# A change to a kernel

A Trainium2 kernel in Tile. Each change is traced through the code before it is run; then its result is given, and at the end why.

## The inputs

From the reference program:

~~~python
kernel_name = 'mk_adj_seq_d1_adj_256_870abe'
def setup_inputs(seed: int = 0):
    np.random.seed(seed)
    _w = jnp.asarray
    def _rec_inputs():
        import jax
        import jax.numpy as jnp
        _gk = jax.random.key(seed)
        x = -9.806e-05 + 1 * jax.random.normal(jax.random.fold_in(_gk, 1), (16, 1024, 256), jnp.float32)
        _a = jax.random.bernoulli(jax.random.fold_in(_gk, 2), 0.00390625, (1024, 1024))
        _a = jnp.logical_or(_a, jnp.swapaxes(_a, -1, -2))
        _a = jnp.logical_or(_a, jnp.eye(1024, dtype=bool))
        _af = _a.astype(jnp.float32)
        _af = _af * jax.random.uniform(jax.random.fold_in(_gk, 3), (1024, 1024), jnp.float32, 0.05, 0.189921)
        adj = _af
        return x, adj
    x, adj = _rec_inputs()
    def _L0_gnn_setup():
        import jax, jax.numpy as jnp
        import numpy as np
        B, C, D = (16, 128, 256)
        key = jax.random.key(seed)
        ks = jax.random.split(key, 12)
        s = 0.05
        return {'h_t': jax.random.normal(ks[0], (B, C, D), jnp.float32), 'A_a': jax.random.normal(ks[1], (C, C), jnp.float32) * s, 'A_m': jax.random.normal(ks[2], (C, C), jnp.float32) * s, 'W1': jax.random.normal(ks[3], (2 * D, D), jnp.float32) * s, 'b1': jax.random.normal(ks[4], (D,), jnp.float32) * s, 'W2': jax.random.normal(ks[5], (D, 1), jnp.float32) * s, 'b2': jax.random.normal(ks[6], (1,), jnp.float32) * s, 'Wa': jax.random.normal(ks[7], (D, D), jnp.float32) * s, 'ba': jax.random.normal(ks[8], (D,), jnp.float32) * s, 'Wm': jax.random.normal(ks[9], (D, D), jnp.float32) * s, 'bm': jax.random.normal(ks[10], (D,), jnp.float32) * s, 'beta1': jnp.float32(1.0), 'beta2': jnp.float32(1.0), 'beta3': jnp.float32(1.0)}
    _L0_gnn_all = _L0_gnn_setup()
    _L0_gnn_in = {k: v for k, v in _L0_gnn_all.items() if k in ('W1', 'b1', 'W2', 'b2', 'Wa', 'ba', 'Wm', 'bm', 'beta1', 'beta2', 'beta3', )}
    del _L0_gnn_all
    return {
        "x": x,
        "adj": adj,
        "L0_gnn_W1": _L0_gnn_in["W1"],
        "L0_gnn_b1": _L0_gnn_in["b1"],
        "L0_gnn_W2": _L0_gnn_in["W2"],
        "L0_gnn_b2": _L0_gnn_in["b2"],
        "L0_gnn_Wa": _L0_gnn_in["Wa"],
        "L0_gnn_ba": _L0_gnn_in["ba"],
        "L0_gnn_Wm": _L0_gnn_in["Wm"],
        "L0_gnn_bm": _L0_gnn_in["bm"],
        "L0_gnn_beta1": _L0_gnn_in["beta1"],
        "L0_gnn_beta2": _L0_gnn_in["beta2"],
        "L0_gnn_beta3": _L0_gnn_in["beta3"],
    }
~~~

## The kernel

This version passes the check below.

~~~python
from contextlib import ExitStack
import concourse.bass as bass
import concourse.tile as tile
from concourse import bass_isa, mybir
from concourse._compat import with_exitstack
FP = mybir.dt.float32
FR = mybir.dt.float32r
I32 = mybir.dt.int32
AF = mybir.ActivationFunctionType
ALU = mybir.AluOpType
AX = mybir.AxisListType
P = 128
@with_exitstack
def kernel_body(
    ctx: ExitStack,
    tc: tile.TileContext,
    x: bass.AP,
    xT: bass.AP,
    adj: bass.AP,
    adjT: bass.AP,
    W1: bass.AP,
    b1: bass.AP,
    W2: bass.AP,
    b2: bass.AP,
    Wa: bass.AP,
    ba: bass.AP,
    Wm: bass.AP,
    bm: bass.AP,
    beta1: bass.AP,
    beta2: bass.AP,
    beta3: bass.AP,
    out: bass.AP,
):
    nc = tc.nc
    B, N, D = x.shape
    NT = N // P
    DC = D // P
    GB = 4
    NG = B // GB
    GD = GB * D
    W = 64
    NW = P // W
    TW = 5
    E = TW * P
    S = 24
    U = W // 2
    Q = 4
    V = W // Q
    QUARTERS = [[0], [0, 1], [1, 2], [2, 3], [3]]
    RC = 5 + S
    BIG = float(N * N)
    assert D == 256 and DC == 2 and NW == 2 and S % 8 == 0 and TW == Q + 1
    const = ctx.enter_context(tc.tile_pool(name="const", bufs=1))
    dram = ctx.enter_context(tc.tile_pool(name="dram", bufs=1, space=bass.MemoryType.DRAM))
    table = [dram.tile([N, 2 * GD], FP, name=f"table{g}") for g in range(NG)]
    adj_flat = adjT.rearrange("v (u one) -> (v u) one", one=1)
    x_rows = x.rearrange("b n d -> n b d")
    xT_rows = xT.rearrange("b (c p) n -> p (b c) n", p=P)
    def load_rows(src, n, name, engine=nc.scalar):
        t = const.tile([P, n], FP, name=name)
        engine.dma_start(t, bass.AP(tensor=src.tensor, offset=src.offset, ap=[[0, P], [1, n]]))
        return t
    def load_weights(src, name, engine=nc.scalar):
        t = const.tile([P, DC, D], FP, name=name)
        engine.dma_start(t, src.rearrange("(c p) k -> p c k", p=P))
        return t
    w_u = load_weights(W1[0:D], "w_u")
    b1_b = load_rows(b1, D, "b1_b")
    w_v = load_weights(W1[D:2 * D], "w_v")
    w2_b = load_rows(W2, D, "w2_b")
    b2_b = load_rows(b2, 1, "b2_b")
    def fixed(shape, name, dt=FP):
        return const.tile(shape, dt, name=name)
    ones = fixed([P, 2], "ones")
    nc.vector.memset(ones[:, 0:1], 1.0)
    nc.vector.memset(ones[:, 1:2], -1.0)
    ukey = fixed([P, N], "ukey")
    nc.vector.tensor_tensor_scan(ukey, ones[:, 0:1].to_broadcast([P, N]), ones[:, 1:2].to_broadcast([P, N]),
                                 float(N + 1), ALU.mult, ALU.add)
    upto = fixed([P, E], "upto")
    nc.vector.tensor_scalar(upto, ukey[:, :E], -1.0, float(N), ALU.mult, ALU.add)
    rows32 = fixed([P, 32], "rows32")
    nc.vector.transpose(rows32, upto[:, :32])
    row = rows32[:, 0:1]
    for q in range(1, P // 32):
        sl = slice(32 * q, 32 * q + 32)
        nc.vector.tensor_scalar(row[sl], row[sl], float(32 * q), None, ALU.add)
    late = fixed([P, 1], "late")
    nc.vector.tensor_scalar(late, row, float(W), None, ALU.is_ge)
    soon = fixed([P, 1], "soon")
    nc.vector.tensor_scalar(soon, row, float(W), None, ALU.is_lt)
    MID = TW // 2
    inw = fixed([P, 1], "inw")
    nc.vector.scalar_tensor_tensor(inw, late, -float(W), row, ALU.mult, ALU.add)
    from_q = fixed([P, NW * Q + 1], "from_q")
    nc.vector.tensor_scalar(from_q, upto[:, :NW * Q + 1], float(V), row, ALU.mult, ALU.is_le)
    hv = fixed([P, NW, Q, 1], "hv")
    nc.vector.tensor_tensor(hv.rearrange("p w q one -> p (w q one)"), from_q[:, :-1], from_q[:, 1:], ALU.subtract)
    mine = fixed([P, Q], "mine")
    nc.vector.tensor_tensor(mine, hv[:, 0, :, 0], hv[:, 1, :, 0], ALU.add)
    upper = fixed([P, 1], "upper")
    nc.vector.tensor_scalar(upper, inw, float(U), None, ALU.is_ge)
    since = fixed([P, 1], "since")
    nc.vector.scalar_tensor_tensor(since, upper, 2.0, mine[:, 1:2], ALU.mult, ALU.add)
    nc.vector.tensor_tensor(since, since, mine[:, 3:4], ALU.add)
    nc.vector.tensor_scalar(since, since, float(P), None, ALU.mult)
    until = fixed([P, 1], "until")
    nc.vector.tensor_scalar(until, since, float(2 * P), None, ALU.add)
    base = fixed([P, 1], "base")
    nc.vector.tensor_scalar(base, upper, float(E), None, ALU.mult)
    low_ = fixed([P, 1], "low_")
    nc.vector.tensor_scalar(low_, mine[:, 1:2], float(P), None, ALU.mult)
    second_ = fixed([P, 1], "second_")
    nc.vector.tensor_scalar(second_, mine[:, 2:3], float(P), None, ALU.mult)
    high_ = fixed([P, 1], "high_")
    nc.vector.tensor_scalar(high_, second_, -1.0, float(E), ALU.mult, ALU.add)
    sums = fixed([P, 4, NW, Q, V], "sums")
    ahead = sums[:, 0].rearrange("p w q v -> p (w q) v")
    same = hv.rearrange("p w q one -> p (w q) one").to_broadcast([P, NW * Q, V])
    nc.vector.memset(sums[:, 1:], 0.0)
    nc.vector.tensor_scalar(ahead, upto[:, :P].rearrange("p (q v) -> p q v", v=V), row, None, ALU.is_gt)
    nc.vector.tensor_tensor(ahead, ahead, same, ALU.mult)
    def of(q, n=1):
        return hv[:, :, q:q + n, :].to_broadcast([P, NW, n, V])
    nc.vector.tensor_tensor(sums[:, 0, :, 2:, :], sums[:, 0, :, 2:, :], of(2, 2), ALU.subtract)
    nc.vector.tensor_copy(sums[:, 1, :, 1:2, :], of(0))
    nc.vector.tensor_scalar(sums[:, 1, :, 2:3, :], of(3), -1.0, None, ALU.mult)
    nc.vector.tensor_copy(sums[:, 2, :, 2:3, :], of(1))
    nc.vector.tensor_tensor(sums[:, 3, :, 2:3, :], of(0), of(1), ALU.add)
    slot_of = fixed([P, NW, TW], "slot_of")
    for w in range(NW):
        nc.vector.tensor_scalar(slot_of[:, w, :], upto[:, :TW], float(P), row, ALU.mult, ALU.add)
    ident = fixed([P, P], "ident")
    nc.vector.tensor_scalar(ident, upto[:, :P], row, None, ALU.is_equal)
    place = upto[:, :W].rearrange("p (q v) -> p q v", v=V)
    slot, nth = upto, upto[:, :S]
    unit = fixed([P, P], "unit", FR)
    nc.vector.tensor_scalar(unit, upto[:, :P], 0.0, None, ALU.is_ge)
    edge = fixed([P, 1], "edge")
    nc.vector.tensor_scalar(edge, inw, 0.0, None, ALU.is_equal)
    def spread(parts, v):
        nc.vector.tensor_copy(parts, v)
        nc.vector.tensor_tensor(parts[W:], v[W:], parts[W:].bitcast(FP), ALU.subtract)
        nc.vector.tensor_scalar(parts, parts.bitcast(FP), edge, None, ALU.mult)
    b1_p = fixed([P, D], "b1_p", FR)
    bias_p = fixed([P, D], "bias_p", FR)
    uidx = const.tile([P, NT * NW, TW], I32, name="uidx")
    vidx = const.tile([P, NT * NW, TW], I32, name="vidx")
    val = const.tile([P, NT * NW, TW], FP, name="val")
    onehot = const.tile([P, NT * NW, 2 * Q, V], mybir.dt.bfloat16, name="onehot")
    whose = const.tile([P, NT * NW, E], mybir.dt.uint8, name="whose")
    thr = const.tile([P, NT], FP, name="thr")
    rest = const.tile([P, NT], FP, name="rest")
    nc.gpsimd.memset(val, 0.0)
    turns = const.tile([P, NT + 1], I32, name="turns")
    main = ctx.enter_context(ExitStack())
    gat = main.enter_context(tc.tile_pool(name="gat", bufs=1))
    one = main.enter_context(tc.tile_pool(name="one", bufs=1))
    big = main.enter_context(tc.tile_pool(name="big", bufs=2))
    hts = main.enter_context(tc.tile_pool(name="hts", bufs=NT // 2 + 1))
    hta = main.enter_context(tc.tile_pool(name="hta", bufs=3))
    wk = main.enter_context(tc.tile_pool(name="wk", bufs=3))
    psc = main.enter_context(tc.tile_pool(name="psc", bufs=2, space=bass.MemoryType.PSUM))
    psa = main.enter_context(tc.tile_pool(name="psa", bufs=1, space=bass.MemoryType.PSUM))
    psm = main.enter_context(tc.tile_pool(name="psm", bufs=2, space=bass.MemoryType.PSUM))
    def small(name):
        return psm.tile([P, 512], FP, name="misc")
    def aside(vt):
        return psc.tile([P, GD], FP, name="pc") if vt < EARLY - 1 else small("pl")
    NF = 5
    EARLY = 4
    fetched = []
    for i in range(NF):
        fetched.append(gat.tile([P, 2 * GD], FP, name=f"fetched{i}"))
    def lists(vt):
        fine = vt >= EARLY
        key = fetched[vt + 1][:, :N] if vt < EARLY else big.tile([P, N], FP, name="key", bufs=1)
        (nc.sync if 2 <= vt < EARLY else nc.gpsimd).dma_start(key, adjT[vt * P:(vt + 1) * P, :])
        yield
        R = wk.tile([P, RC], FP, name="R", bufs=4)
        top = R[:, 5:5 + S]
        count = wk.tile([P, 1], FP, name="count", bufs=4)
        unread = one.tile([P, N], mybir.dt.uint8, name="unread")
        if fine:
            nc.vector.scalar_tensor_tensor(key[:, :N // 2], key[:, :N // 2], 0.0, ukey[:, :N // 2],
                                           ALU.not_equal, ALU.mult)
            yield
        rest_ = slice(N // 2 if fine else 0, N)
        nc.vector.scalar_tensor_tensor(key[:, rest_], key[:, rest_], 0.0, ukey[:, rest_], ALU.not_equal, ALU.mult)
        nc.scalar.activation(unread, key, AF.Sign, accum_out=count)
        yield
        cand = wk.tile([P, N // P, 8], FP, name="cand", bufs=2)
        for c in range(N // P):
            nc.vector.max(cand[:, c, :], key[:, c * P:(c + 1) * P])
            if fine and c == N // P // 2 - 1:
                yield
        yield
        cut = wk.tile([P, 1], FP, name="cut", bufs=2)
        nc.vector.tensor_reduce(cut, cand[:, :, 7], AX.X, ALU.max)
        keys = cand.rearrange("p c e -> p (c e)")
        nc.vector.scalar_tensor_tensor(keys, keys, cut, keys, ALU.is_ge, ALU.mult)
        for s in range(0, S, 8):
            nc.vector.max(top[:, s:s + 8], keys)
            if s + 8 < S:
                nc.vector.scalar_tensor_tensor(keys, keys, top[:, s + 7:s + 8], keys, ALU.is_lt, ALU.mult)
            if fine and s == 8:
                yield
        used = wk.tile([P, S], FP, name="used", bufs=4)
        nc.vector.tensor_scalar(used, top, 0.0, None, ALU.is_gt, ALU.add, accum_out=R[:, 0:1])
        nc.vector.tensor_scalar(R[:, 2:3], row, float(N), float(vt * P * N), ALU.mult, ALU.add)
        nc.vector.memset(R[:, 3:4], 1.0)
        nc.vector.tensor_copy(R[:, 4:5], inw)
        yield
        pw = aside(vt)
        for i in range(4):
            nc.tensor.matmul(pw[:, i:i + 1], sums[:, i].rearrange("p w q v -> p (w q v)"), R[:, 0:1],
                             start=True, stop=True)
        yield
        first = R[:, 1:2]
        from_ = wk.tile([P, 1], FP, name="from", bufs=4)
        nc.vector.tensor_scalar(from_, pw[:, 1:2], base, low_, ALU.add, ALU.max)
        nc.vector.scalar_tensor_tensor(first, from_, high_, pw[:, 0:1], ALU.min, ALU.add)
        nc.vector.tensor_scalar(from_, pw[:, 2:3], second_, since, ALU.add, ALU.max)
        nc.vector.tensor_tensor(from_, pw[:, 3:4], from_, ALU.max)
        held = wk.tile([P, 1], FP, name="held", bufs=4)
        nc.vector.tensor_scalar(held, first, -1.0, until, ALU.mult, ALU.add)
        nc.vector.tensor_scalar(held, held, 0.0, R[:, 0:1], ALU.max, ALU.min)
        nc.vector.scalar_tensor_tensor(held, first, from_, held, ALU.is_ge, ALU.mult)
        nc.vector.tensor_tensor(R[:, 0:1], held, first, ALU.add)
        nc.vector.tensor_tensor(rest[:, vt:vt + 1], count, held, ALU.subtract)
        yield
        mark = big.tile([P, E], FP, name="made", bufs=1)
        nc.vector.tensor_scalar(mark, slot, R[:, 0:1], None, ALU.is_lt)
        none = wk.tile([P, 1], FP, name="none", bufs=4)
        nc.vector.tensor_scalar(none, held, 0.0, float(N + 1), ALU.is_equal, ALU.mult)
        nc.vector.tensor_scalar(held, held, -1.0, None, ALU.add)
        nc.vector.scalar_tensor_tensor(mark, slot, first, mark, ALU.is_ge, ALU.mult)
        last = wk.tile([P, 1], FP, name="last", bufs=4)
        nc.vector.scalar_tensor_tensor(used, nth, held, top, ALU.is_equal, ALU.mult, accum_out=last)
        nc.vector.tensor_tensor(thr[:, vt:vt + 1], last, none, ALU.add)
        if fine:
            yield
        RR = wk.tile([P, NW, RC], FP, name="RR", bufs=2)
        few = wk.tile([P, E], mybir.dt.uint8, name="few", bufs=2)
        nc.scalar.copy(few, mark)
        for w, mine in enumerate((soon, late)):
            nc.vector.tensor_scalar(RR[:, w, :], R, mine, None, ALU.mult)
        yield
        for w in range(NW):
            for h in range(2):
                (nc.gpsimd if vt < EARLY else nc.scalar).dma_start(whose[h * W:(h + 1) * W, vt * NW + w, :], few[w * W:(w + 1) * W])
        pe = aside(vt)
        for j in range(TW):
            nc.tensor.matmul(pe[:, j * NW * RC:(j + 1) * NW * RC], mark[:, j * P:(j + 1) * P],
                             RR.rearrange("p w r -> p (w r)"), start=True, stop=True)
        M = NW * TW
        L = wk.tile([P, M, RC], FP, name="L", bufs=2)
        nc.scalar.copy(L.rearrange("p (w j) r -> p w j r", w=NW),
                       pe[:, :M * RC].rearrange("p (j w r) -> p w j r", w=NW, r=RC))
        yield
        s_of = wk.tile([P, M], FP, name="s_of", bufs=2)
        nc.vector.tensor_tensor(s_of, slot_of.rearrange("p w j -> p (w j)"), L[:, :, 1], ALU.subtract)
        eq = wk.tile([P, M, S], FP, name="eq", bufs=1)
        nc.vector.tensor_tensor(eq, nth.unsqueeze(1).to_broadcast([P, M, S]),
                                s_of.unsqueeze(2).to_broadcast([P, M, S]), ALU.is_equal)
        if fine:
            yield
        nc.vector.tensor_tensor(eq, eq, L[:, :, 5:], ALU.mult)
        k_of = wk.tile([P, M], FP, name="k_of", bufs=2)
        nc.vector.tensor_reduce(k_of, eq, AX.X, ALU.add)
        if fine:
            yield
        sl = slice(vt * NW, (vt + 1) * NW)
        nc.vector.tensor_scalar(uidx[:, sl].rearrange("p w j -> p (w j)"), k_of, -1.0, float(N), ALU.mult, ALU.add)
        nc.vector.tensor_tensor(k_of, L[:, :, 2], k_of, ALU.subtract)
        nc.vector.scalar_tensor_tensor(k_of, L[:, :, 3], -BIG, k_of, ALU.mult, ALU.add)
        nc.vector.tensor_scalar(vidx[:, sl].rearrange("p w j -> p (w j)"), k_of, BIG + N, None, ALU.add)
        wanted.extend((i, j) for i in range(vt * NW, (vt + 1) * NW) for j in range(TW))
        yield
        col = L.rearrange("p (w j) r -> p w j r", w=NW)
        for i in range(2):
            nc.vector.tensor_tensor(
                onehot[:, sl].rearrange("p w (q i) v -> p w q i v", i=2)[:, :, :, i, :],
                place.unsqueeze(1).to_broadcast([P, NW, Q, V]),
                col[:, :, i:i + Q, 4:5].to_broadcast([P, NW, Q, V]), ALU.is_equal)
    wanted = []
    def fetch_val(n):
        for i, j in wanted[:n]:
            nc.gpsimd.indirect_dma_start(
                out=val[:, i, j:j + 1], out_offset=None, in_=adj_flat,
                in_offset=bass.IndirectOffsetOnAxis(ap=vidx[:, i, j:j + 1], axis=0),
                bounds_check=N * N - 1, oob_is_err=False)
        del wanted[:n]
    longest = const.tile([P, NT], FP, name="longest")
    def count_rest():
        most = const.tile([P, 1], FP, name="most")
        nc.vector.tensor_reduce(most, longest, AX.X, ALU.max)
        nc.vector.tensor_copy(turns[:, :NT], longest)
        nc.vector.tensor_copy(turns[:, NT:], most)
    due = {}
    def after(step, f):
        due.setdefault(step, []).append(f)
    FIRST = 6
    order = [(g, vt) for some in (range(FIRST), range(FIRST, NT)) for g in range(2) for vt in some]
    again = [(g, vt) for g, vt in order if vt >= FIRST]
    order += [(g, vt) for g in range(2, NG) for vt in range(NT)]
    hTs, begun = {}, set()
    alone = [(NG - 1, vt) for vt in range(2, 5)]
    def load_hT(k, apart=False):
        g, nt = k
        blocks = [k]
        if k in begun or k in alone:
            t = hta.tile([P, GB, DC, P], FP, name="hT_")
        else:
            t = hts.tile([P, GB, DC, 2 * P], FP, name="hT")
            if nt + 1 < NT:
                blocks.append((g, nt + 1))
        n = P * len(blocks)
        for c in range(0, n, P) if apart else (0,):
            m = P if apart else n
            nc.sync.dma_start(t.rearrange("p b c n -> p (b c) n")[:, :, c:c + m],
                              xT_rows[:, g * GB * DC:(g + 1) * GB * DC, nt * P + c:nt * P + c + m])
        for i, k in enumerate(blocks):
            hTs[k] = t[:, :, :, i * P:(i + 1) * P]
            begun.add(k)
    def copy_h(k, engine=nc.scalar):
        g, nt = k
        engine.dma_start(table[g][nt * P:(nt + 1) * P, GD:].rearrange("n (b d) -> n b d", b=GB),
                            x_rows[nt * P:(nt + 1) * P, g * GB:(g + 1) * GB, :])
    def half_product(p, hT, wt, h, begun):
        for bb in range(2):
            for i in range(DC):
                nc.tensor.matmul(p[:, bb * D:(bb + 1) * D], hT[:, 2 * h + bb, i, :], wt[:, i, :],
                                 start=(i == 0 and not begun), stop=(i == DC - 1), skip_group_check=begun)
    def add_row(p, parts):
        nc.tensor.matmul(p, unit, parts.unsqueeze(1).to_broadcast([P, 2, D]),
                         start=True, stop=False, skip_group_check=True)
    def rows(k, tab=None):
        g, nt = k
        tab = big.tile([P, GD], FP, name="tab") if tab is None else tab
        for h in range(2):
            step = yield
            c = slice(2 * h * D, (2 * h + 2) * D)
            p = small("p")
            half_product(p, hTs[k], w_u, h, False)
            nc.scalar.copy(tab[:, c], p)
            if h == 1 and k in again:
                del hTs[k]
        after(step + 1, lambda: nc.sync.dma_start(table[g][nt * P:(nt + 1) * P, :GD], tab))
    cuts = {}
    def halves(k):
        X = cuts[k] = big.tile([P, NW, GD], FR, name="X")
        low = one.tile([P, GD], FP, name="low")
        for h in range(2):
            step = yield
            c = slice(2 * h * D, (2 * h + 2) * D)
            p = small("p")
            add_row(p, b1_p)
            half_product(p, hTs[order[k]], w_v, h, True)
            nc.scalar.copy(X[:, 0, c], p)
            nc.scalar.copy(low[:, c], p)
        after(step + (2 if k else 1), lambda: nc.vector.tensor_tensor(low, low, X[:, 0, :].bitcast(FP), ALU.subtract))
        yield
        nc.scalar.copy(X[W:, 1, :], X[W:, 0, :].bitcast(FP))
        for w in range(NW):
            yield
            nc.scalar.copy(X[(1 - w) * W:(2 - w) * W, w, :], low[w * W:(w + 1) * W])
    engines = mybir.EngineType
    main.enter_context(tc.manual_schedule(
        engines={engines.PE, engines.DVE, engines.Activation, engines.Pool, engines.SP}))
    def do(step):
        for f in due.pop(step, ()):
            f()
    def go(gen, step):
        try:
            gen.send(step)
        except StopIteration:
            pass
    T = TW * NW
    BS = NG * NT
    def where(n):
        k, s = divmod(n, T)
        w, j = divmod(s, TW)
        return k, *order[k], w, j
    def fetch(n):
        k, g, vt, w, j = where(n)
        nc.gpsimd.indirect_dma_start(
            out=fetched[n % NF], out_offset=None, in_=table[g],
            in_offset=bass.IndirectOffsetOnAxis(ap=uidx[:, vt * NW + w, j:j + 1], axis=0),
            bounds_check=N - 1, oob_is_err=False)
    made = [lists(vt) for vt in range(NT)]
    turn = [(g, vt) for g in range(2) for vt in (*range(FIRST, NT), *range(FIRST))]
    tabs = [fetched[0][:, :GD], *(f[:, GD:] for f in fetched)]
    for i in range(NT):
        if i < 2:
            next(made[i])
        if i % 2 == 0:
            load_hT(turn[i], i == 0)
        if i in (5, 7):
            next(made[i // 2])
    COPIES = 2
    for i in range(COPIES):
        copy_h(turn[i], nc.sync)
    script = ("r 0 0", "r r 0", "r 1", "0 r 1 1", "0 0 r r", "1 r 0 2 2", "r r 0 0 v 2", "1 1 r r",
              "2 r 1 r", "2 2 r r 1 1 h", "2 h 3 3", "2 2 h 3", "f h h 3", "3 3")
    m = 0
    piece = None
    parts = halves(0)
    for t, turns_ in enumerate(script):
        step = t - 100
        do(step)
        for c in turns_.split():
            if c == "r":
                if m % 2 == 0:
                    piece = rows(turn[m // 2], tabs[m // 2] if m // 2 < len(tabs) else None)
                    next(piece)
                go(piece, step)
                if m % 2 == 0 and m // 2 + COPIES < NT:
                    copy_h(turn[m // 2 + COPIES], nc.sync)
                m += 1
            elif c == "h":
                go(parts, step)
            elif c == "v":
                fetch_val(T)
                spread(b1_p, b1_b)
                next(parts)
            elif c == "f":
                for n in range(NF):
                    fetch(n)
            else:
                next(made[int(c)], None)
    do(len(script) - 100)
    def scale_late():
        nc.vector.tensor_scalar(ba_b, ba_b, be2, None, ALU.mult)
        nc.vector.scalar_tensor_tensor(bias, bias, be3, ba_b, ALU.mult, ALU.add)
        spread(bias_p, bias)
        nc.vector.tensor_scalar(w_a, w_a, be2, None, ALU.mult)
        nc.vector.tensor_scalar(w_m, w_m, be3, None, ALU.mult)
    marks, pcs, accs, evs, hbs, LTs, lefts = {}, {}, {}, {}, {}, {}, {}
    def load_mark(q):
        marks[q] = big.tile([P, E], FR, name="mark")
        nc.scalar.copy(marks[q], whose[:, order[q // NW][1] * NW + q % NW, :])
    def expand(n):
        k, g, vt, w, j = where(n)
        pcs[n] = psc.tile([P, GD], FP, name="pc")
        for h in range(2):
            c = slice(2 * h * D, (2 * h + 2) * D)
            nc.tensor.matmul(pcs[n][:, c], marks[n // TW][:, j * P:(j + 1) * P], cuts[k][:, w, c],
                             start=True, stop=True)
    def left_adj(n):
        k, g, vt, w, j = where(n)
        i = vt * NW + w
        m = len(QUARTERS[j])
        o = max(2 * j - 1, 0)
        lefts[n] = wk.tile([P, 2, GB, 2, V], FP, name="left")
        nc.scalar.activation(lefts[n][:, :m, :, 0, :], onehot[:, i, o:o + m, :].unsqueeze(2).to_broadcast([P, m, GB, V]),
                             AF.Copy, scale=val[:, i, j:j + 1])
    def gate(n):
        k, g, vt, w, j = where(n)
        t = one.tile([P, GB, D], FP, name="t")
        nc.vector.tensor_tensor(t, fetched[n % NF][:, :GD].rearrange("p (b d) -> p b d", b=GB),
                                pcs.pop(n).rearrange("p (b d) -> p b d", b=GB), ALU.add)
        sc = wk.tile([P, GB], FP, name="sc")
        for b in range(GB):
            nc.vector.scalar_tensor_tensor(t[:, b, :], t[:, b, :], 0.0, w2_b,
                                           ALU.max, ALU.mult, accum_out=sc[:, b:b + 1])
        gt = wk.tile([P, GB], FP, name="gt")
        nc.scalar.activation(gt, sc, AF.Sigmoid, bias=b2_b)
        for b in range(GB):
            m = len(QUARTERS[j])
            nc.scalar.activation(lefts[n][:, :m, b, 1, :], lefts[n][:, :m, b, 0, :], AF.Copy, scale=gt[:, b:b + 1])
    def aggregate(n):
        k, g, vt, w, j = where(n)
        left, f = lefts.pop(n), fetched[n % NF]
        for i, q in enumerate(QUARTERS[j]):
            h, r = divmod(q, 2)
            first = j == h * MID and r == 0
            if first:
                accs[h] = psa.tile([P, 2, D], FP, name=f"acc{h}")
            for b in range(GB):
                nc.tensor.matmul(accs[h][b * 2 * V:(b + 1) * 2 * V, r, :],
                                 left[:, i, b].rearrange("p k v -> p (k v)"), f[:, GD + b * D:GD + (b + 1) * D],
                                 start=first, stop=(j == q + 1), skip_group_check=True)
    def half_end(n, q):
        evs[q] = one.tile([P, 2, D], FP, name=f"ev{q}")
        nc.scalar.copy(evs[q], accs.pop(q))
    def turn_over(k, w, q, step):
        if w == 0 and q == 0:
            LTs[k] = one.tile([P, DC, GB, 2, P], FP, name="LT")
        LT = LTs[k]
        pt = small("pt")
        ev = evs.pop(q)
        for i in range(4):
            r, c = divmod(i, DC)
            nc.tensor.transpose(pt[:, i * P:(i + 1) * P], ev[:, r, c * P:(c + 1) * P], ident)
        v = slice(w * W + q * U, w * W + (q + 1) * U)
        r = (w * W + q * U) // V
        nc.scalar.copy(LT.rearrange("p c b k (r v) -> p r (c b k) v", v=V)[:, r:r + 2],
                       pt.rearrange("p (r i v) -> p r i v", r=2, v=V))
        apart = k == BS - 1 and w == NW - 1
        if not apart:
            if not q:
                return
            v = slice(w * W, (w + 1) * W)
        def times_h():
            m = LT[:, :, :, 0, v]
            nc.vector.tensor_tensor(m, m, hTs[order[k]].rearrange("p b c n -> p c b n")[:, :, :, v], ALU.mult)
            if w == NW - 1 and q == 1:
                del hTs[order[k]]
        after(step + (1 if k == BS - 1 else 2), times_h)
    def block_end(k):
        g, vt = order[k]
        hb = hbs[k]
        z = big.tile([P, GB, D], FP, name="z", bufs=1)
        for h in range(2):
            for i, wt in ((1, w_a), (0, w_m)):
                step = yield
                if i:
                    pz = small("pz")
                    add_row(pz, bias_p)
                for bb in range(2):
                    for c in range(DC):
                        nc.tensor.matmul(pz[:, bb * D:(bb + 1) * D], LTs[k][:, c, 2 * h + bb, i, :], wt[:, c, :],
                                         start=False, stop=(i == 0 and c == DC - 1), skip_group_check=True)
            sl = slice(2 * h, 2 * h + 2)
            nc.scalar.copy(z[:, sl], pz.rearrange("p (b d) -> p b d", b=2))
            after(step + 2, lambda sl=sl: nc.vector.scalar_tensor_tensor(z[:, sl], hb[:, sl], be1, z[:, sl],
                                                                         ALU.mult, ALU.add))
        after(step + 3, lambda: nc.sync.dma_start(
            out[g * GB:(g + 1) * GB, vt * P:(vt + 1) * P, :].rearrange("b p d -> p b d"), z))
        del hbs[k], LTs[k]
    tails = [(0, W, 0), (0, W, 1), (W, U, 2), (W + U, U, 3)]
    def tail_rows(t, v, m, f):
        g, vt = order[BS - 1]
        for i in range(P // m):
            b = g * GB + i + (f * P // m if m == W else 0)
            yield hbs[BS - 1][i * m:(i + 1) * m, f, :], t[b, vt * P + v:vt * P + v + m, :]
    def tail(parts, step):
        LT, hb = LTs[BS - 1], hbs[BS - 1]
        v, m, f = parts[0]
        c = P // m
        pz = small("pz")
        n = len(parts) * D
        nc.tensor.matmul(pz[:, :n], unit, bias_p.unsqueeze(1).to_broadcast([P, len(parts), D]),
                         start=True, stop=False, skip_group_check=True)
        for i, wt in enumerate((w_m, w_a)):
            for r in range(len(parts)):
                for d in range(DC):
                    for b in range(c):
                        bb = r * c + b
                        nc.tensor.matmul(pz[b * m:(b + 1) * m, r * D:(r + 1) * D], LT[:, d, bb, i, v:v + m],
                                         wt[:, d, :], start=False, stop=(i == 1 and d == DC - 1), skip_group_check=True)
            if i == 0:
                step = yield
        def add():
            z = hb[:, f:f + len(parts), :]
            nc.vector.scalar_tensor_tensor(z, z, be1, pz[:, :n].rearrange("p (r d) -> p r d", d=D), ALU.mult, ALU.add)
            for part in parts:
                for i, (z, o) in enumerate(tail_rows(out, *part)):
                    (nc.scalar if i % 2 else nc.sync).dma_start(o, z)
        after(step + 1, add)
    advance = {0: (3,), 2: (3,), 4: (3,)}
    for i, n in zip(range(EARLY, NT), (0, 19, 48, 88)):
        for o in (0, *range(4, 20)):
            advance[n + o] = (*advance.get(n + o, ()), i)
    loads, at = {}, {}
    def plan(blocks, ns):
        for k, (load, *pieces) in zip(blocks, ns):
            loads[load] = k
            at.update((n, k) for n in pieces)
    plan(turn[NT:], ((0, 8, 11), (5, 12, 15), (7, 18, 21), (12, 23, 25), (24, 32, 35), (31, 38, 41), (44, 51, 52),
                     (46, 53, 54)))
    plan([(2, vt) for vt in range(NT)], ((64, 72, 73), *((60 + 10 * i, 68 + 10 * i, 71 + 10 * i) for i in range(1, NT))))
    plan([(3, vt) for vt in range(NT)], ((131, 148, 151), (139, 158, 161), (158, 168, 171), (163, 178, 181),
                                         (170, 188, 191), (183, 194, 198), (188, 202, 208), (203, 214, 218)))
    plan(again, ((103,), (113,), (125,), (133,)))
    copied = set(turn[:NT])
    end = parts = piece = last = None
    load_mark(0)
    for n in range(2):
        expand(n)
    left_adj(0)
    total = BS * T
    for n in range(total + 2):
        k, s = divmod(n, T)
        if 1 <= n <= total:
            aggregate(n - 1)
            fetch_val(2)
            if n - 1 + NF < total:
                fetch(n - 1 + NF)
            if n % TW in (0, MID + 1):
                half_end(n - 1, 0 if n % TW else 1)
        if n < total:
            gate(n)
            if n + 1 < total:
                left_adj(n + 1)
        if n % TW == 1 and n // TW + 1 < total // TW:
            load_mark(n // TW + 1)
        do(n)
        if n + 2 < total:
            expand(n + 2)
        if n == 1:
            w_a = load_weights(Wa, "w_a", nc.sync)
            w_m = load_weights(Wm, "w_m", nc.sync)
            bias = load_rows(bm, D, "bias", nc.sync)
            ba_b = load_rows(ba, D, "ba_b", nc.sync)
            be1 = load_rows(beta1, 1, "be1", nc.sync)
            be2 = load_rows(beta2, 1, "be2", nc.sync)
            be3 = load_rows(beta3, 1, "be3", nc.sync)
            after(10, scale_late)
        if s == 0 and 0 < k < BS:
            hbs[k - 1] = big.tile([P, GB, D], FP, name="h_blk", bufs=1)
            g, vt = order[k - 1]
            nc.sync.dma_start(hbs[k - 1], x_rows[vt * P:(vt + 1) * P, g * GB:(g + 1) * GB, :])
        if n == total - 6:
            hbs[BS - 1] = hta.tile([P, GB, DC, P], FP, name="hT_").rearrange("p b c n -> p b (c n)")
            for v, m, f in tails:
                for h, o in tail_rows(x, v, m, f):
                    nc.sync.dma_start(h, o)
        for i in advance.get(n, ()):
            next(made[i], None)
        if (s == 1 and 0 < k < BS) or n == total:
            turn_over(k - 1, 1, 1, n)
        if s in (3, 4, 5, 6) and 0 < k < BS:
            if s == 3:
                end = block_end(k - 1)
                next(end)
            go(end, n)
        if s == 7 and k < BS:
            turn_over(k, 0, 0, n)
            turn_over(k, 0, 1, n)
        if s == 9 and k < BS:
            turn_over(k, 1, 0, n)
        if n == total - 2:
            end = tail(tails[:2], n)
            next(end)
        elif n == total - 1:
            go(end, n)
        elif n >= total:
            end = tail([tails[2 + n - total]], n)
            next(end)
            go(end, n)
            go(end, n)
        if k + 1 < BS and s in (0, 2, 3, 5, 6):
            if s == 0:
                parts = halves(k + 1)
                next(parts)
            go(parts, n)
        if n in loads:
            if loads[n] not in copied:
                copy_h(loads[n])
                copied.add(loads[n])
            if loads[n] not in hTs:
                load_hT(loads[n])
        if n in at:
            if at[n] != last:
                last = at[n]
                piece = rows(last)
                next(piece)
            go(piece, n)
        if n == 100:
            nc.gpsimd.partition_all_reduce(longest, rest, P, bass_isa.ReduceOp.max)
            after(n + 12, count_rest)
    do(total + 2)
    assert not due and not hTs and all(next(x, None) is None for x in made)
    main.close()
    any_left = nc.values_load(turns[0:1, NT:NT + 1], min_val=0, max_val=N,
                              skip_runtime_bounds_check_because="a count of at most N")
    with tc.If(any_left > 0):
        with ExitStack() as s2:
            fb = s2.enter_context(tc.tile_pool(name="fb", bufs=1))
            fw = s2.enter_context(tc.tile_pool(name="fw", bufs=2))
            fps = s2.enter_context(tc.tile_pool(name="fps", bufs=1, space=bass.MemoryType.PSUM))
            for vt in range(NT):
                hb = fb.tile([P, B, D], FP, name="fb_h")
                nc.sync.dma_start(hb, x_rows[vt * P:(vt + 1) * P, :, :])
                pvb = fb.tile([P, B, D], FP, name="fb_pv")
                for b in range(B):
                    hT = fw.tile([P, DC, P], FP, name="fb_hT")
                    nc.sync.dma_start(hT, xT_rows[:, b * DC:(b + 1) * DC, vt * P:(vt + 1) * P])
                    pp = fps.tile([P, D], FP, name="fb_pp")
                    for c in range(DC):
                        nc.tensor.matmul(pp, hT[:, c, :], w_v[:, c, :], start=(c == 0), stop=(c == DC - 1))
                    nc.vector.tensor_tensor(pvb[:, b, :], pp, b1_b, ALU.add)
                adj_b = fb.tile([P, N], FP, name="fb_adj")
                nc.sync.dma_start(adj_b, adjT[vt * P:(vt + 1) * P, :])
                key = fb.tile([P, N], FP, name="fb_key")
                nc.vector.scalar_tensor_tensor(key, adj_b, 0.0, ukey, ALU.not_equal, ALU.mult)
                nc.vector.scalar_tensor_tensor(key, key, thr[:, vt:vt + 1], key, ALU.is_lt, ALU.mult)
                am = fb.tile([P, 2, B, D], FP, name="fb_am")
                nc.vector.memset(am, 0.0)
                f = fb.tile([P, 2 * GD], FP, name="fb_f")
                nc.vector.memset(f, 0.0)
                n_turns = nc.values_load(turns[0:1, vt:vt + 1], min_val=0, max_val=N,
                                         skip_runtime_bounds_check_because="a count of at most N")
                with tc.For_i(0, n_turns, 1):
                    top = fw.tile([P, 8], FP, name="fb_top")
                    nc.vector.max(top, key)
                    idx = fw.tile([P, 1], I32, name="fb_idx")
                    nc.vector.tensor_scalar(idx, top[:, 0:1], -1.0, float(N), ALU.mult, ALU.add)
                    v1 = fw.tile([P, 1], FP, name="fb_val")
                    pick = fw.tile([P, N], FP, name="fb_pick", bufs=1)
                    nc.vector.scalar_tensor_tensor(pick, ukey, top[:, 0:1], adj_b, ALU.is_equal, ALU.mult,
                                                   accum_out=v1)
                    nc.vector.scalar_tensor_tensor(key, key, top[:, 0:1], key, ALU.is_lt, ALU.mult)
                    for g in range(NG):
                        nc.gpsimd.indirect_dma_start(
                            out=f, out_offset=None, in_=table[g],
                            in_offset=bass.IndirectOffsetOnAxis(ap=idx, axis=0),
                            bounds_check=N - 1, oob_is_err=False)
                        sc = fw.tile([P, GB], FP, name="fb_sc")
                        for b in range(GB):
                            hid = fw.tile([P, D], FP, name="fb_hid")
                            nc.vector.tensor_tensor(hid, f[:, b * D:(b + 1) * D], pvb[:, g * GB + b, :], ALU.add)
                            nc.vector.scalar_tensor_tensor(hid, hid, 0.0, w2_b, ALU.max, ALU.mult,
                                                           accum_out=sc[:, b:b + 1])
                        wt = fw.tile([P, GB], FP, name="fb_wt")
                        nc.scalar.activation(wt, sc, AF.Sigmoid, bias=b2_b)
                        nc.vector.tensor_scalar(wt, wt, v1, None, ALU.mult)
                        for b in range(GB):
                            hu = f[:, GD + b * D:GD + (b + 1) * D]
                            gb = g * GB + b
                            nc.vector.scalar_tensor_tensor(am[:, 0, gb, :], hu, v1, am[:, 0, gb, :],
                                                           ALU.mult, ALU.add)
                            nc.vector.scalar_tensor_tensor(am[:, 1, gb, :], hu, wt[:, b:b + 1], am[:, 1, gb, :],
                                                           ALU.mult, ALU.add)
                nc.vector.tensor_tensor(am[:, 0], am[:, 0], hb, ALU.mult)
                ob = out[:, vt * P:(vt + 1) * P, :].rearrange("b p d -> p b d")
                nc.sync.dma_start(hb, ob)
                for b in range(B):
                    pt = fps.tile([P, 2, DC, P], FP, name="fb_pt")
                    lt = fw.tile([P, 2, DC, P], FP, name="fb_lt")
                    for k in range(2):
                        for c in range(DC):
                            nc.tensor.transpose(pt[:, k, c, :], am[:, k, b, c * P:(c + 1) * P], ident)
                    nc.vector.tensor_copy(lt, pt)
                    pz = fps.tile([P, D], FP, name="fb_pz")
                    for k, w in enumerate((w_m, w_a)):
                        for c in range(DC):
                            nc.tensor.matmul(pz, lt[:, k, c, :], w[:, c, :],
                                             start=(k == 0 and c == 0), stop=(k == 1 and c == DC - 1))
                    nc.vector.tensor_tensor(hb[:, b, :], pz, hb[:, b, :], ALU.add)
                nc.sync.dma_start(ob, hb)
_W = ["W1", "b1", "W2", "b2", "Wa", "ba", "Wm", "bm", "beta1", "beta2", "beta3"]
_OUTS = [((16, 1024, 256), "float32")]
def kernel(**inputs):
    import numpy as _np
    import concourse.bacc as _bacc
    import concourse.tile as _tile
    from concourse import mybir as _mybir
    from concourse.bass_utils import run_bass_kernel_spmd as _run
    nc = _bacc.Bacc("TRN2", target_bir_lowering=False, num_devices=1)
    x, adj = _np.asarray(inputs["x"]), _np.asarray(inputs["adj"])
    laid = {"x": x, "xT": x.transpose(0, 2, 1), "adj": adj, "adjT": adj.T}
    for name in _W:
        a = _np.asarray(inputs["L0_gnn_" + name])
        laid[name] = a if name in ("W1", "Wa", "Wm") else a.reshape(-1)
    arrays, args = {}, []
    for name, a in laid.items():
        a = _np.ascontiguousarray(a)
        arrays[f"in_{name}_dram"] = a
        args.append(nc.dram_tensor(f"in_{name}_dram", a.shape, _mybir.dt.from_np(a.dtype), kind="ExternalInput").ap())
    for i, (shape, dtype) in enumerate(_OUTS):
        dt = _mybir.dt.from_np(_np.dtype(dtype))
        args.append(nc.dram_tensor(f"out_{i}_dram", shape, dt, kind="ExternalOutput").ap())
    with _tile.TileContext(nc) as tc:
        kernel_body(tc, *args)
    r = _run(nc, [arrays], core_ids=[0])
    return r.results[0]["out_0_dram"]
~~~

## The check

Each version is built for the chip and then run in the instruction-level simulator with its race detector on. The run must end, and the outputs must be finite and agree with the reference within bounds. A version can fail by a data race, a semaphore race, a deadlock, NaN or inf, wrong values, a read of memory that it has not written, or a refusal by the build. The simulator fills memory that was never written with NaN and refuses most reads of bytes that still belong to an earlier tile. Tile gives a tile its slot at its first write; tiles of one tag take their slots in the order in which the code first writes them, while other ready work may be reordered; a deadlock over slots is found when the kernel is built. The race detector takes semaphore waits and drains, with what follows from them, as order. Queue order serves between TensorE's matmuls and transposes, except in the row-tile case below; on another engine it does not order a compute instruction's write after an earlier compute instruction's read, whatever the distance. It also counts as data races, when nothing orders them, two engines on one PSUM bank and 32-partition quadrant, reads included; two matmuls from different row tiles of one tiling mode into one bank and quadrant; and two Pool instructions in which different Q7 cores both read or both write the same 16 partitions, the cores being counted from each operand's start partition. A wait on an engine's compute instruction covers its earlier compute instructions. Most reads of SBUF or PSUM bytes last written under another tensor's name are refused, padding included.

## Change 1, to the kernel above

~~~diff
--- before.py
+++ after.py
@@ -173,79 +173,95 @@
     for i in range(NF):
         fetched.append(gat.tile([P, 2 * GD], FP, name=f"fetched{i}"))
     def lists(vt):
-        fine = vt >= EARLY
         key = fetched[vt + 1][:, :N] if vt < EARLY else big.tile([P, N], FP, name="key", bufs=1)
         (nc.sync if 2 <= vt < EARLY else nc.gpsimd).dma_start(key, adjT[vt * P:(vt + 1) * P, :])
-        yield
+        yield "load"
         R = wk.tile([P, RC], FP, name="R", bufs=4)
         top = R[:, 5:5 + S]
         count = wk.tile([P, 1], FP, name="count", bufs=4)
         unread = one.tile([P, N], mybir.dt.uint8, name="unread")
-        if fine:
-            nc.vector.scalar_tensor_tensor(key[:, :N // 2], key[:, :N // 2], 0.0, ukey[:, :N // 2],
-                                           ALU.not_equal, ALU.mult)
-            yield
-        rest_ = slice(N // 2 if fine else 0, N)
-        nc.vector.scalar_tensor_tensor(key[:, rest_], key[:, rest_], 0.0, ukey[:, rest_], ALU.not_equal, ALU.mult)
+        for c in range(0, N, N if vt < EARLY else N // 2):
+            c = slice(c, c + (N if vt < EARLY else N // 2))
+            nc.vector.scalar_tensor_tensor(key[:, c], key[:, c], 0.0, ukey[:, c], ALU.not_equal, ALU.mult)
+            yield "op"
+        yield "slot"
         nc.scalar.activation(unread, key, AF.Sign, accum_out=count)
-        yield
+        yield "cut"
         cand = wk.tile([P, N // P, 8], FP, name="cand", bufs=2)
         for c in range(N // P):
             nc.vector.max(cand[:, c, :], key[:, c * P:(c + 1) * P])
-            if fine and c == N // P // 2 - 1:
-                yield
-        yield
+            if c < N // P - 1:
+                yield "op"
+        yield "cut"
         cut = wk.tile([P, 1], FP, name="cut", bufs=2)
         nc.vector.tensor_reduce(cut, cand[:, :, 7], AX.X, ALU.max)
+        yield "op"
         keys = cand.rearrange("p c e -> p (c e)")
         nc.vector.scalar_tensor_tensor(keys, keys, cut, keys, ALU.is_ge, ALU.mult)
+        yield "op"
         for s in range(0, S, 8):
             nc.vector.max(top[:, s:s + 8], keys)
+            yield "op"
             if s + 8 < S:
                 nc.vector.scalar_tensor_tensor(keys, keys, top[:, s + 7:s + 8], keys, ALU.is_lt, ALU.mult)
-            if fine and s == 8:
-                yield
+                yield "op"
         used = wk.tile([P, S], FP, name="used", bufs=4)
         nc.vector.tensor_scalar(used, top, 0.0, None, ALU.is_gt, ALU.add, accum_out=R[:, 0:1])
+        yield "op"
         nc.vector.tensor_scalar(R[:, 2:3], row, float(N), float(vt * P * N), ALU.mult, ALU.add)
+        yield "op"
         nc.vector.memset(R[:, 3:4], 1.0)
+        yield "op"
         nc.vector.tensor_copy(R[:, 4:5], inw)
-        yield
+        yield "step"
         pw = aside(vt)
         for i in range(4):
             nc.tensor.matmul(pw[:, i:i + 1], sums[:, i].rearrange("p w q v -> p (w q v)"), R[:, 0:1],
                              start=True, stop=True)
-        yield
+        yield "wait"
         first = R[:, 1:2]
         from_ = wk.tile([P, 1], FP, name="from", bufs=4)
         nc.vector.tensor_scalar(from_, pw[:, 1:2], base, low_, ALU.add, ALU.max)
+        yield "op"
         nc.vector.scalar_tensor_tensor(first, from_, high_, pw[:, 0:1], ALU.min, ALU.add)
+        yield "op"
         nc.vector.tensor_scalar(from_, pw[:, 2:3], second_, since, ALU.add, ALU.max)
+        yield "op"
         nc.vector.tensor_tensor(from_, pw[:, 3:4], from_, ALU.max)
+        yield "op"
         held = wk.tile([P, 1], FP, name="held", bufs=4)
         nc.vector.tensor_scalar(held, first, -1.0, until, ALU.mult, ALU.add)
+        yield "op"
         nc.vector.tensor_scalar(held, held, 0.0, R[:, 0:1], ALU.max, ALU.min)
+        yield "op"
         nc.vector.scalar_tensor_tensor(held, first, from_, held, ALU.is_ge, ALU.mult)
+        yield "op"
         nc.vector.tensor_tensor(R[:, 0:1], held, first, ALU.add)
+        yield "op"
         nc.vector.tensor_tensor(rest[:, vt:vt + 1], count, held, ALU.subtract)
-        yield
+        yield "cut"
         mark = big.tile([P, E], FP, name="made", bufs=1)
         nc.vector.tensor_scalar(mark, slot, R[:, 0:1], None, ALU.is_lt)
+        yield "op"
         none = wk.tile([P, 1], FP, name="none", bufs=4)
         nc.vector.tensor_scalar(none, held, 0.0, float(N + 1), ALU.is_equal, ALU.mult)
+        yield "op"
         nc.vector.tensor_scalar(held, held, -1.0, None, ALU.add)
+        yield "op"
         nc.vector.scalar_tensor_tensor(mark, slot, first, mark, ALU.is_ge, ALU.mult)
+        yield "op"
         last = wk.tile([P, 1], FP, name="last", bufs=4)
         nc.vector.scalar_tensor_tensor(used, nth, held, top, ALU.is_equal, ALU.mult, accum_out=last)
+        yield "op"
         nc.vector.tensor_tensor(thr[:, vt:vt + 1], last, none, ALU.add)
-        if fine:
-            yield
+        yield "op"
         RR = wk.tile([P, NW, RC], FP, name="RR", bufs=2)
         few = wk.tile([P, E], mybir.dt.uint8, name="few", bufs=2)
+        yield "slot"
         nc.scalar.copy(few, mark)
         for w, mine in enumerate((soon, late)):
             nc.vector.tensor_scalar(RR[:, w, :], R, mine, None, ALU.mult)
-        yield
+        yield "step"
         for w in range(NW):
             for h in range(2):
                 (nc.gpsimd if vt < EARLY else nc.scalar).dma_start(whose[h * W:(h + 1) * W, vt * NW + w, :], few[w * W:(w + 1) * W])
@@ -257,32 +273,38 @@
         L = wk.tile([P, M, RC], FP, name="L", bufs=2)
         nc.scalar.copy(L.rearrange("p (w j) r -> p w j r", w=NW),
                        pe[:, :M * RC].rearrange("p (j w r) -> p w j r", w=NW, r=RC))
-        yield
+        yield "wait"
         s_of = wk.tile([P, M], FP, name="s_of", bufs=2)
         nc.vector.tensor_tensor(s_of, slot_of.rearrange("p w j -> p (w j)"), L[:, :, 1], ALU.subtract)
+        yield "op"
         eq = wk.tile([P, M, S], FP, name="eq", bufs=1)
         nc.vector.tensor_tensor(eq, nth.unsqueeze(1).to_broadcast([P, M, S]),
                                 s_of.unsqueeze(2).to_broadcast([P, M, S]), ALU.is_equal)
-        if fine:
-            yield
+        yield "op"
         nc.vector.tensor_tensor(eq, eq, L[:, :, 5:], ALU.mult)
+        yield "op"
         k_of = wk.tile([P, M], FP, name="k_of", bufs=2)
         nc.vector.tensor_reduce(k_of, eq, AX.X, ALU.add)
-        if fine:
-            yield
+        yield "op"
         sl = slice(vt * NW, (vt + 1) * NW)
         nc.vector.tensor_scalar(uidx[:, sl].rearrange("p w j -> p (w j)"), k_of, -1.0, float(N), ALU.mult, ALU.add)
+        yield "op"
         nc.vector.tensor_tensor(k_of, L[:, :, 2], k_of, ALU.subtract)
+        yield "op"
         nc.vector.scalar_tensor_tensor(k_of, L[:, :, 3], -BIG, k_of, ALU.mult, ALU.add)
+        yield "op"
         nc.vector.tensor_scalar(vidx[:, sl].rearrange("p w j -> p (w j)"), k_of, BIG + N, None, ALU.add)
+        yield "op"
         wanted.extend((i, j) for i in range(vt * NW, (vt + 1) * NW) for j in range(TW))
-        yield
+        yield "cut"
         col = L.rearrange("p (w j) r -> p w j r", w=NW)
         for i in range(2):
             nc.vector.tensor_tensor(
                 onehot[:, sl].rearrange("p w (q i) v -> p w q i v", i=2)[:, :, :, i, :],
                 place.unsqueeze(1).to_broadcast([P, NW, Q, V]),
                 col[:, :, i:i + Q, 4:5].to_broadcast([P, NW, Q, V]), ALU.is_equal)
+            if i == 0:
+                yield "op"
     wanted = []
     def fetch_val(n):
         for i, j in wanted[:n]:
@@ -388,7 +410,9 @@
             out=fetched[n % NF], out_offset=None, in_=table[g],
             in_offset=bass.IndirectOffsetOnAxis(ap=uidx[:, vt * NW + w, j:j + 1], axis=0),
             bounds_check=N - 1, oob_is_err=False)
-    made = [lists(vt) for vt in range(NT)]
+    def whole(pieces):
+        return (said for said in pieces if said not in ("op", "slot"))
+    made = [whole(lists(vt)) if vt < EARLY else lists(vt) for vt in range(NT)]
     turn = [(g, vt) for g in range(2) for vt in (*range(FIRST, NT), *range(FIRST))]
     tabs = [fetched[0][:, :GD], *(f[:, GD:] for f in fetched)]
     for i in range(NT):
@@ -455,6 +479,18 @@
         lefts[n] = wk.tile([P, 2, GB, 2, V], FP, name="left")
         nc.scalar.activation(lefts[n][:, :m, :, 0, :], onehot[:, i, o:o + m, :].unsqueeze(2).to_broadcast([P, m, GB, V]),
                              AF.Copy, scale=val[:, i, j:j + 1])
+    running = []
+    def piece_of(r, n):
+        said = next(r[0], None)
+        if said is None:
+            running.remove(r)
+        else:
+            r[1:] = said not in ("slot", "step"), n + {"load": 4, "wait": 2, "slot": 1, "step": 1}.get(said, 0)
+    def fill(n, gap=True):
+        for r in running:
+            if r[1] == gap and r[2] <= n:
+                piece_of(r, n)
+                break
     def gate(n):
         k, g, vt, w, j = where(n)
         t = one.tile([P, GB, D], FP, name="t")
@@ -462,6 +498,7 @@
                                 pcs.pop(n).rearrange("p (b d) -> p b d", b=GB), ALU.add)
         sc = wk.tile([P, GB], FP, name="sc")
         for b in range(GB):
+            fill(n)
             nc.vector.scalar_tensor_tensor(t[:, b, :], t[:, b, :], 0.0, w2_b,
                                            ALU.max, ALU.mult, accum_out=sc[:, b:b + 1])
         gt = wk.tile([P, GB], FP, name="gt")
@@ -560,9 +597,7 @@
                     (nc.scalar if i % 2 else nc.sync).dma_start(o, z)
         after(step + 1, add)
     advance = {0: (3,), 2: (3,), 4: (3,)}
-    for i, n in zip(range(EARLY, NT), (0, 19, 48, 88)):
-        for o in (0, *range(4, 20)):
-            advance[n + o] = (*advance.get(n + o, ()), i)
+    start_list = dict(zip((0, 16, 48, 88), range(EARLY, NT)))
     loads, at = {}, {}
     def plan(blocks, ns):
         for k, (load, *pieces) in zip(blocks, ns):
@@ -619,6 +654,10 @@
                     nc.sync.dma_start(h, o)
         for i in advance.get(n, ()):
             next(made[i], None)
+        if n in start_list:
+            running.append([made[start_list[n]], True, n])
+            piece_of(running[-1], n)
+        fill(n, False)
         if (s == 1 and 0 < k < BS) or n == total:
             turn_over(k - 1, 1, 1, n)
         if s in (3, 4, 5, 6) and 0 < k < BS:
@@ -658,7 +697,7 @@
                 piece = rows(last)
                 next(piece)
             go(piece, n)
-        if n == 100:
+        if n == 120:
             nc.gpsimd.partition_all_reduce(longest, rest, P, bass_isa.ReduceOp.max)
             after(n + 12, count_rest)
     do(total + 2)
~~~

### Trace

**Step 1. The hunks in order.**
- `lists`: `fine` goes; every `yield` gets a label and many `yield "op"` are added. Tags and shapes stay (`key`, `made`, `R`, `RR`, `few`, `L`, `eq`, `misc`).
- `whole(...)` drops "op" and "slot" for lists 0 to 3; lists 4 to 7 stay raw.
- `running`, `piece_of`, `fill` are new.
- `gate` calls `fill(n)` before each of its four score instructions.
- `advance` keeps only list 3; `start_list` is {0: 4, 16: 5, 48: 6, 88: 7}.
- The main loop starts lists and calls `fill(n, False)` after `expand(n + 2)` and the `advance` pieces.
- The all-reduce over `rest` moves from n == 100 to n == 120, so `count_rest` runs at 132.

**Step 2. Early lists.** Do lists 0 to 3 still break where the script expects? The old non-fine path had nine yields: load, Sign, candidates, R, pw, rest, RR, L, wanted. After filtering, the labels are load, cut, cut, step, wait, cut, step, wait, cut: again nine, at the same places. With `vt < EARLY`, `range(0, N, N)` makes one trip with slice 0..1024. The generator now yields a string, but the value of `next(made[3], None)` is not used, so it behaves as before. List 3 takes one piece in the setup loop, six in the script and three at n = 0, 2, 4: ten, the last being the `onehot` piece.

**Step 3. The pump's bookkeeping.** `r[1:] = said not in ("slot", "step"), n + {...}` assigns a two-item tuple to slots 1 and 2: a gap flag and an earliest n. "load" gives gap at n+4, "wait" gap at n+2, "slot" and "step" non-gap at n+1, "op" and "cut" gap at n. `running.remove(r)` happens inside the loop over `running`, but `break` follows, so nothing is skipped wrongly. The end is reached after the second `onehot` operation, because only i == 0 yields.

**Step 4. List 4 by hand.** DMA at n=0, ready 4.
- n=4: two key halves, then the empty piece up to "slot" (ready 5, non-gap).
- n=5: Sign.
- n=6, 7: eight `max`.
- n=8, 9, 10: eleven operations, "step".
- n=11: four pw matmuls, "wait" to 13.
- n=13, 14, 15: nine operations through `rest`, then three of the mark group.
- n=16: mark, last, thr, "slot". n=17: `few` and RR.
- n=18: whose DMAs, pe matmuls, L copy, "wait" to 20.
- n=20, 21, 22: nine operations through `wanted`, then two `onehot`.

Done at 22. First consumers of vt=4 are block k=4: `fetch(40)` at n=36 reads `uidx`, `load_mark(8)` at n=36 reads `whose`, `left_adj(40)` at n=39 reads `onehot` and `val`. Ten `wanted` entries at two per n from 23 finish by 27. All writes precede.

**Step 5. List 5, with overlap.** DMA at 16, ready 20, but list 4 comes first in `running`. At n=22 the fourth fill takes the first key half; n=23 the second half and "slot"; n=24 Sign; 25, 26 maxes; 27 to 29 eleven operations; 30 pw; 32 to 34 through `rest` and three more; 35 "slot"; 36 `few`; 37 pe and L; 39 to 41 finish. `fetch(50)` is at 46, `load_mark(10)` at 46, `left_adj(50)` at 49. `wanted` is extended in the gate of 41, and 42 to 46 fetch all ten. This is the tightest list, and every write still precedes its first read in code.

**Step 6. Lists 6 and 7.** `order` puts vt=6 at k=12 (n=120) and vt=7 at k=13 (n=130). List 6: ready 52, Sign 53, pw 59, reads 61, pe 66, done 70; its first read is at 116. List 7: ready 92, Sign 93, pw 99, `rest` at 103, pe 106, done 110; its first read is at 126. The all-reduce at 120 comes after the `rest` write at 103, so all eight columns are written. `turns` is written at 132 and read after `main.close()`.

**Step 7. Single-slot tags.** `key` has bufs=1: list 5's DMA at 16 needs list 4's last reads (Sign at 5, maxes at 7); list 6 at 48 follows 26, list 7 at 88 follows 55. `made` has bufs=1: list 5 writes at 34, after list 4's matmuls and `few` at 17 and 18. `eq`: 20 to 21, then 39. `unread` is written only at Sign. No first write waits for a read that comes later in the code.

**Step 8. PSUM `misc`, two slots.** pw is now held from the non-gap fill at n to the gate at n+2, longer than before. Can PE stall on a third tile whose release DVE cannot reach?
- List 4, 11 to 13: after pw come the `turn_over` pt at 11, rows at 11, halves at 12, rows at 12, each with its `nc.scalar.copy` right behind. The two-part `pz` starts at s=3 of n=13, after that gate's reads.
- Lists 5 (30 to 32), 6 (59 to 61) and 7 (99 to 101) meet only halves at s=0 and pt at s=1 or 9.

No `pz` overlaps a held pw, so one slot keeps turning over through ACT. Even were a PE tile to wait for pw's own slot, would DVE reach the reads? `gate(n+2)` needs `expand(n + 2)`, issued in iteration n before `fill(n, False)`, and a fetch issued at n-2. For list 4, `times_h` from 11 falls in `do(13)`, after the gate, and the `low` subtraction from 12 falls in `do(14)`. DVE reaches the reads; no cycle.

pe is read by ACT in its own piece. At 66 and 106 (s=6) one `pz` is live beside it, making two tiles.

**Step 9. Order and legality.** The instructions themselves are unchanged and each keeps its order within its list. The Trainium skill's VectorE page warns that DVE back-to-back does not make a read-after-write safe; the tiles here are all tracked, so Tile places the semaphores. Inserted operations write none of `t`, `sc` or `w2_b`, so the gate's values are untouched. pw and pcs belong to different tiles, hence different banks, which satisfies the PSUM page's bank rule. The first STT on pw takes one PSUM tensor; pointer scalars do not count. Moving the all-reduce leaves its Pool neighbours as indirect DMAs.

**Step 10. The end.** `assert ... all(next(x, None) is None for x in made)`: lists 4 to 7 ended at 22, 41, 70, 110, and 0 to 3 as before. No space changes.

**Step 11. Forecast.** No fault was found. The riskiest new access is DVE's late read of pw, closed by `expand(n + 2)` standing before `fill(n, False)`; next is list 5's `val`, closed by ten fetches by 46 against `left_adj(50)` at 49. A pass is expected, with residual risk in slot waits at build time.

Verdict before the run: it passes the check (chance of passing: 88 in 100).

### Result

The version passed the check. It also gave the right result on a Trainium2 chip.

## Why change 1 passed

A near version read memory that it had not written, or went out of bounds:

~~~text
RuntimeError: Attempt to read data for sbuf tensor rest_140 (id: 41) accessed memory that's partially uninitialized
~~~

From that version to this one:

~~~diff
--- before.py
+++ after.py
@@ -698,5 +698,5 @@
                 next(piece)
             go(piece, n)
-        if n == 100:
+        if n == 120:
             nc.gpsimd.partition_all_reduce(longest, rest, P, bass_isa.ReduceOp.max)
             after(n + 12, count_rest)
~~~

The place most easily broken is the reduction over `rest`. `partition_all_reduce(longest, rest, P, ...)` reads all eight columns, and the new pump delays the last one.

List 7 starts at n=88 and becomes ready at 92. `Sign` goes out at 93, the eight `max` at 94 and 95, the eleven operations to "step" at 96 to 98, and the pw matmuls at 99. "wait" then holds the list until 101. Four fills per gate put the ninth operation, `nc.vector.tensor_tensor(rest[:, vt:vt + 1], count, held, ALU.subtract)`, in the gate of n=103.

The near version differs only in `if n == 100:`. There column 7 has no earlier writer in the code, so Tile has no write to order the read after. The simulator refused the read of `rest_140` as "partially uninitialized"; the message does not name the column, but by the count it is the eighth. `if n == 120:` places the reduction seventeen iterations after the write.

The kernel before the change could use 100 because its fixed `advance` table ran the same subtraction at n=99. The rule comes from the code and the message: a tracked dependency makes a read wait only for writes already issued.

The trace in hindsight. The forecast was right. Step 6 decided it: `rest` for list 7 recounts to n=103, and "The all-reduce at 120 comes after the `rest` write at 103". The near run agrees with that count.

Step 7 is false in "`eq`: 20 to 21": the four fills of n=20 issue `s_of`, both `eq` operations and the `tensor_reduce` that reads `eq` last, so list 4 is done with it at 20. The next write at 39 stands, and the conclusion with it.

The pass settles the doubt about slot waits at build time left open in step 11. No step rested on a left-out line.

To carry over. When work issued at fixed iterations is handed to a pump that fills gaps, recount the iteration of the last write to every shared buffer, and compare it with each reader still pinned to a fixed iteration.
